# A change to a kernel

A Trainium2 kernel in raw Bass. Each change is traced through the code before it is run; then its result is given, and at the end why.

## The inputs

From the reference program:

~~~python
kernel_name = 'mk_xattn_seq_d4_seqx_r4_85a322'
~~~

The reference program's inputs, by name, type and shape:

~~~text
x: float32 [8, 112, 320]
ctx_2048: float32 [8, 375, 512]
fside_Bx4x4_0: float32 [8, 4, 4]
fside_S_0: float32 [112]
L0_xattn_to_q_w: float32 [320, 320]
L0_xattn_to_k_w: float32 [512, 320]
L0_xattn_to_v_w: float32 [512, 320]
L0_xattn_to_k_object_w: float32 [512, 320]
L0_xattn_to_v_object_w: float32 [512, 320]
L0_xattn_to_k_others_w: float32 [512, 320]
L0_xattn_to_v_others_w: float32 [512, 320]
L0_xattn_to_k_ip_w: float32 [512, 320]
L0_xattn_to_v_ip_w: float32 [512, 320]
L0_xattn_to_out_w: float32 [320, 320]
L0_xattn_to_out_b: float32 [320]
L1_xattn_w_q: float32 [320, 320]
L1_xattn_w_k: float32 [512, 320]
L1_xattn_w_v: float32 [512, 320]
L1_xattn_w_k_ip: float32 [512, 320]
L1_xattn_w_v_ip: float32 [512, 320]
L1_xattn_w_out: float32 [320, 320]
L1_xattn_b_out: float32 [320]
L2_xattn_Wq: float32 [320, 320]
L2_xattn_Wk: float32 [320, 512]
L2_xattn_Wv: float32 [320, 512]
L2_xattn_Wk_ip: float32 [320, 512]
L2_xattn_Wv_ip: float32 [320, 512]
L2_xattn_Wo: float32 [320, 320]
L2_xattn_bo: float32 [320]
L3_xattn_W_q: float32 [320, 320]
L3_xattn_W_k: float32 [512, 320]
L3_xattn_W_v: float32 [512, 320]
L3_xattn_W_k_ip: float32 [512, 320]
L3_xattn_W_v_ip: float32 [512, 320]
L3_xattn_W_out: float32 [320, 320]
L3_xattn_b_out: float32 [320]
~~~

## The kernel

This version passes the check below. Parts that the changes do not touch are left out, as marked.

~~~python
from contextlib import ExitStack
import concourse.bass as bass
from concourse import mybir
F32 = mybir.dt.float32
BF16 = mybir.dt.bfloat16
ACT = mybir.ActivationFunctionType
ALU = mybir.AluOpType
AX = mybir.AxisListType
B, SQ, C, T, CC = 8, 112, 320, 375, 512
H, D = 20, 16
SCALE = D ** -0.5
NEG = -10000.0
EPS = 1e-12
SEM_SCALE = 0.5
TXT = 77
MAIN = [367, 367, 375, 371]
SEGS = [[(0, TXT), (TXT, 367)], [(0, 367)], [(0, TXT), (TXT, 375)], [(0, 371)]]
# ... lines 18 to 20 left out
NT = 3
# ... lines 22 to 24 left out
LAYERS = 4
UNITS = LAYERS * B
GROUPS = 5
CHUNKS = GROUPS * NT
VW = 22
BURSTS = [(0, 1), (2, 3), (4,)]
ONE_COL, R_COL, N_COL = 16, 17, 21
# ... lines 32 to 35 left out
TWOS = H // 2
# ... lines 37 to 39 left out
L3 = 3 * B
# ... lines 41 to 55 left out
def rows_of(l, c):
    return min(128, MAIN[l] - 128 * c)
# ... lines 58 to 61 left out
def two_segments(u):
    return len(SEGS[layer(u)]) == 2
def left_nth(u):
    return sum(1 for v in range(u + 1) if two_segments(v) and v % 3 == u % 3)
def small_nth(u):
    return sum(1 for v in range(u + 1) if small_groups(v))
def burst_of(g):
# ... lines 69 to 74 stand in the diff
    return sum(small_groups(v) for v in range(u + 1))
def parts_of(u, p):
    kind, i = PIECES[layer(u)][p]
    return 3 if kind == "K" and i < 2 and len(SEGS[layer(u)]) == 2 else 2
def passes(n, count, columns=128):
    return count * 2 * max(n / 1200, columns / 1200 + 0.005)
def kv_us(u, p, part):
    l = layer(u)
    kind, i = PIECES[l][p]
    t0, t1 = SEGS[l][-1]
# ... lines 85 to 88 left out
    return passes(T - 128 * i if kind == "G" else C, 2)
def fractions(s):
    steps = []
    if s + 1 < UNITS:
# ... lines 93 to 105 left out
    if 0 <= s < UNITS:
        steps += [(0.10 + 0.80 * n / TWOS, "s", s, n) for n in range(TWOS)]
        steps.append((0.91, "M", s, 0))
    if 1 <= s <= UNITS:
        u = s - 1
        first, span = 0.14, 0.76
        steps += [(first + span * k / CHUNKS, "b", u, k) for k in range(CHUNKS)]
        for g in range(GROUPS):
            last = first + span * (3 * g + 2) / CHUNKS
            if layer(u) == 3 or g == BURSTS[burst_of(g)][-1]:
                steps.append((last + 0.055, "pv", u, g))
# ... lines 117 to 131 left out
class Plan:
# ... lines 133 to 136 left out
    def add(self, engine, kind, u, n, us, place, after, chain=None, lag=0.15, moves=None):
        key = (engine, kind, u, n)
        chain = (engine, chain or kind)
        after = [a for a in after if a is not None]
# ... lines 141 to 149 left out
        for key, (_, _, _, _, after) in self.steps.items():
# ... lines 151 to 203 left out
def make_plan():
    plan = Plan()
    add = plan.add
# ... lines 207 to 211 left out
        for fraction, kind, u, n in fractions(s):
            place[kind, u, n] = now + fraction * length
        now += length
    def pe(kind, u, n, us, after, lag=0.25):
        return add("PE", kind, u, n, us, place[kind, u, n], after,
                   "late" if kind in ("T", "R") else "values" if kind in ("n", "g") else None, lag)
    def follow(engine, kind, u, n, us, after, chain=None, lag=0.12, then=0.0, moves=None):
        base = max([place.get(a[1:], 0.0) if a[0] == "PE" or a not in plan.steps else plan.steps[a][3]
                    for a in after if a] + [0.0])
        return add(engine, kind, u, n, us, base + then, after, chain, lag, moves)
    def past(engine, kind, u, n=0):
        return (engine, kind, u, n) if (engine, kind, u, n) in plan.steps else None
# ... lines 224 to 226 left out
    def unit_front(u):
# ... lines 228 to 236 left out
        for p, (kind, i) in enumerate(PIECES[l]):
# ... lines 238 to 241 left out
            for part in range(parts_of(u, p)):
# ... lines 243 to 247 left out
                if part == 0:
                    first = last
# ... lines 250 to 255 left out
                three = follow("POOL", "k", u, p, 0.15 + wide / 520 + 0.2 * small_groups(u),
                               [two, past("DVE", "Xt", [0, 1, 1, 2][l]) if batch(u) == 0 and SMALL[l] else None])
# ... lines 258 to 298 left out
        if u == 0:
# ... lines 300 to 302 left out
            for kind, us, at, moves in (("left", 2.6, 30.0, 4.0), ("Sv", 1.2, 30.0, 5.4), ("x", 2.6, 30.0, 3.5), ("WO", 1.3, slots[1] + 20.0, 1.5)):
                add("SP", kind, 0, 0, us, at, [packs[-1], packed], "later", moves=moves)
        for n in range(TWOS):
            s = pe("s", u, n, 0.316, [packed, packs[n // 8], ring("s", u * TWOS + n - 1)])
            us = sum(0.15 + 2 * (t1 - t0) / 960 for t0, t1 in SEGS[l]) + 0.17 * (small_groups(u) > 0)
            top = follow("DVE", "s", u, n, us, [s] + ([past("PE", "M", u - 1), past("DVE", "m", u - 1),
                                                       past("DVE", "h2", u - 3)] if n == 0 else []))
        m = pe("M", u, 0, 0.12, [top, past("ACT", "M2", u - 1)])
        plan.takes[m] = "misc"
        one = follow("ACT", "M", u, 0, 0.3, [m, past("ACT", "M2", u - 1)])
# ... lines 313 to 316 left out
        if l < 2:
            shift = follow("DVE", "m", u, 0, 0.8 if l == 0 else 1.3, [top], then=0.5)
            power = follow("ACT", "m", u, 0, 0.36, [shift])
            follow("DVE", "e", u, 0, 1.2, [power, past_small("PE", "t", u)], "e")
    def ring(kind, n):
        if n < 0:
            return None
        if kind == "s":
            return ("DVE", "s", n // TWOS, n % TWOS)
        return ("ACT", "e", n // CHUNKS, n % CHUNKS)
# ... lines 327 to 330 left out
    def past_small(engine, kind, u):
        earlier = [w for w in range(u) if small_groups(w)]
        return past(engine, kind, earlier[-1]) if earlier else None
    def unit_back(u):
        l = layer(u)
        if l == 3:
            follow("POOL", "one", u, 0, 0.25, [past("DVE", "o3", u - 3, GROUPS - 1), past("PE", "pv", u - 3, GROUPS - 1)])
        else:
            follow("POOL", "one", u, 0, 0.25, [past("PE", "pv", u - 3, GROUPS - 1)])
        if small_groups(u):
            loaded = add("ACT", "l", u, 0, 0.45 * small_groups(u), slots[u + 1] + 8.0,
                         [past_small("POOL", "w", u), past("SP", "small", [0, 1, 1, 2][l]) if batch(u) == 0 else None,
                          ("PE", "s", u, TWOS - 1) if u < 2 else None], moves=0.7)
            ready = follow("POOL", "w", u, 0, 0.8, [loaded, past_small("PE", "P", u), ("POOL", "const", 0, 0)], then=6.0)
        values = [("ACT", "v", u, p) for p, (kind, _) in enumerate(PIECES[l]) if kind == "V"][-1]
# ... lines 346 to 352 stand in the diff
            if c == 0 and gn >= 0:
                freed = ("PE", "pv", gn // GROUPS, BURSTS[burst_of(gn % GROUPS)][-1]) if gn < L3 * GROUPS else \
                    ("DVE", "z", gn // GROUPS, NT * (gn % GROUPS) + 2)
            e = follow("ACT", "e", u, k, 0.58, [b, freed])
            burst = [g] if l == 3 else BURSTS[burst_of(g)]
# ... lines 358 to 388 stand in the diff
            copied = follow("ACT", "t", u, 0, 0.38, [t, past("PE", "T", u - 2)])
            plan.leaves[copied] = t
            p = pe("P", u, 0, 0.63 if small_groups(u) == 2 else 0.53, [copied, ready])
            plan.takes[p] = "misc"
            copied = follow("ACT", "P", u, 0, 0.45, [p, past_small("DVE", "A", u)])
            plan.leaves[copied] = p
            final = follow("DVE", "A", u, 0, 0.48, [copied, final])
        turned = pe("T", u, 0, 0.35, [final])
        plan.takes[turned] = "misc"
        pair = u // 2
        copied = follow("ACT", "T", u, 0, 0.48, [turned, past("PE", "R", pair - 1, 1)])
        plan.leaves[copied] = turned
        for part in range(2 if u % 2 else 0):
            out = pe("R", pair, part, [2.0, 1.14][part], [copied, past("SP", "WO", l)])
# ... lines 403 to 407 left out
    def setup(i):
        x = pe("X", i, 0, 2.4, [past("SP", "WS", i), past("SP", "small", i - 1)])
# ... lines 410 to 413 left out
        copied = follow("ACT", "X", i, 0, 0.5, [x, past("SP", "small", i - 1)])
# ... lines 415 to 424 left out
        if i < 2:
            add("SP", "WS", i + 1, 0, 1.3, place["X", i, 0] + (60.0 if i == 0 else 20.0), [x], moves=5.4)
        else:
            add("SP", "W", 1, 0, 1.3, place["X", i, 0] + 20.0, [x], moves=5.4)
        if i == 0:
            add("POOL", "rows", 2, 0, 1.0, place["X", i, 0] + 1.0, [x, ("POOL", "rows", 0, 0)], "rows", moves=0.5)
    setup(0)
    for u in range(UNITS):
# ... lines 433 to 438 left out
        if u == 7:
            norms = pe("N", 0, 0, 0.25, [("DVE", "mask", 0, 0), ("PE", "Q", 3, 1)])
            plan.takes[norms] = "misc"
            total = follow("DVE", "N", 0, 0, 0.4, [norms])
            plan.leaves[total] = norms
            root = follow("ACT", "N", 0, 0, 1.6, [total])
# ... lines 445 to 458 left out
ORDER, PLACES = make_plan()
TENSOR, SCALAR, VECTOR, POOL, SYNC = [ORDER[e] for e in ("PE", "ACT", "DVE", "POOL", "SP")]
def banks():
    bank, before, held = {}, {}, {}
    for _, kind, u, n in TENSOR:
# ... lines 464 to 468 left out
BANK, BEFORE = banks()
# ... lines 470 to 472 left out
def build(nc, ins, out_t):
    dram_vs = nc.dram_tensor("small_v", (B, 5, 4, C), F32, kind="Internal").ap()
    with ExitStack() as ctx:
        def sb(name, shape, dt=F32):
            return ctx.enter_context(nc.sbuf_tensor(name, shape, dt))
        def sem(name):
            return ctx.enter_context(nc.semaphore(name))
# ... lines 480 to 506 left out
        ZT = [sb(f"gp{k}", [128, NT, 4 * SQ]) for k in range(2)]
# ... lines 508 to 512 left out
        OTS = sb("o_heads", [128, GROUPS, 2, SQ])
# ... lines 514 to 522 left out
        QN = sb("sem_norm", [SQ, 3, H])
        QZ = sb("sem_sum", [SQ, H])
        QS = sb("sem", [SQ, H, 4])
# ... lines 526 to 543 left out
        ANY = sb("any_inside", [SQ, B])
# ... lines 545 to 551 left out
        NSEL = sb("norm_select", [128, VW])
        SEG = sb("segments", [4, T], BF16)
        def bank(name):
            return ctx.enter_context(nc.psum_tensor(name, [128, 512], F32))
        SB_ = ctx.enter_context(nc.psum_tensor("scores", [128, 2, 512], F32))
        ST = [bank("scores_t0"), bank("scores_t1")]
        KVB = [bank("kv0"), bank("kv1")]
        OT = bank("o_acc")
# ... lines 560 to 582 left out
        s_ready, s_used = sem("s_ready"), sem("s_used")
        m_ready, m1_ready, m2_ready, m_packed = sem("m_ready"), sem("m1_ready"), sem("m2_ready"), sem("m_packed")
        st_ready, exp_done, pv_done, ot_used = sem("st_ready"), sem("exp_done"), sem("pv_done"), sem("ot_used")
        gp_ready, z_ready = sem("gp_ready"), sem("z_ready")
        z_pair, z_summed, n_added, o_done = sem("z_pair"), sem("z_summed"), sem("n_added"), sem("o_done")
# ... lines 588 to 590 left out
        sq_ready, sq_done = sem("sq_ready"), sem("sq_done")
        o2_ready, h_used, o_ready = sem("o2_ready"), sem("h_used"), sem("o_ready")
        otf_ready, otf_copied, y_ready, x_ready = sem("otf_ready"), sem("otf_copied"), sem("y_ready"), sem("x_ready")
# ... lines 594 to 599 stand in the diff
            rows = QP[u % 3][D * r:D * r + D, :, :]
            if n == QORDER.index(part):
                if u > 2:
                    engine.wait_ge(st_ready, CHUNKS * (u - 2))
# ... lines 604 to 618 left out
        def pack_rows(engine, k, s):
            engine.dma_start(KP[k][PROWS:XROWS, :, :],
                         SEG[:, :].rearrange("p (o t) -> p o t", o=1).to_broadcast([4, H, T])).then_inc(s, 16)
        @block.sync
        def _(sp):
            def load_w(name, dst, s):
                sp.dma_start(dst[:, :, :], ins[name].rearrange("(k p) c -> p k c", p=128)).then_inc(s, 16)
            def load_third(name, dst, s):
                sp.dma_start(dst[:, 0:2, :], ins[name][0:256, :].rearrange("(k p) c -> p k c", p=128)).then_inc(s, 16)
                sp.dma_start(dst[64:128, 2, :], ins[name][256:C, :]).then_inc(s, 16)
# ... lines 629 to 657 left out
            def pack_k(u, i, r):
                rows, part = KP[u % 3][D * r:D * r + D, :, :], KPARTS[r]
                if r == 0:
                    if u > 2:
                        sp.wait_ge(st_ready, CHUNKS * (u - 2))
# ... lines 663 to 667 left out
                else:
                    b0 = second_half(layer(u))
                    sp.dma_start(rows[:, 16:H, 0:HALF], KC[2][0:64, part, 0:HALF]).then_inc(k_packed[1], 16)
                    sp.dma_start(rows[:, 16:H, HALF:T],
                                 KC[2][64:128, part, b0:b0 + T - HALF]).then_inc(k_packed[1], 16)
            def place_left(u):
                sp.wait_ge(vl_copied, layer(u) // 2 + 1)
                if u > 2:
                    sp.wait_ge(pv_done, len(BURSTS) * (u - 2))
# ... lines 677 to 718 left out
        def _(pe):
            mm = nc.tensor.matmul
# ... lines 721 to 749 left out
            def kv_bank_free(use):
# ... lines 751 to 753 left out
                if kind == "g":
                    pe.wait_ge(z_ready, CHUNKS * (u - L3) + n + 1)
# ... lines 756 to 759 left out
                elif what == "G":
                    pe.wait_ge(g_ready, 3 * (u - L3) + i + 1)
# ... lines 762 to 798 left out
            def kv_piece(u, p, part):
                l, ct = layer(u), CT[u % 2]
                kind, i = PIECES[l][p]
                dst = KVB[BANK["kv", u, p]]
# ... lines 803 to 813 left out
                if kind == "K" and i == 2:
# ... lines 815 to 820 left out
                    for at in range(len(order) // 2 * part, len(order) // 2 * (part + 1)):
                        which, k = order[at], order[:at].count(order[at])
                        w, lo, hi, p0, d0 = keys[which]
# ... lines 824 to 885 left out
            def scores(u, n):
# ... lines 887 to 892 left out
                if u or n:
                    pe.wait_ge(s_used, u * TWOS + n)
                for e in range(2):
                    h = 2 * n + e
                    last = mm(SB_[0:SQ, e, 0:T], QP[u % 3][0:PROWS, h, :], KP[u % 3][0:PROWS, h, :],
                              start=True, stop=True)
                last.then_inc(s_ready, 1)
            def maxima(u):
                pe.wait_ge(s_used, (u + 1) * TWOS)
                misc_free(("M", u, 0))
                nc.tensor.transpose(MI[0:2 * H, 0:SQ], MX[:, :], IDN[0:SQ, 0:SQ]).then_inc(m_ready, 1)
            def small_t(u):
                pe.wait_ge(ps_ready, small_nth(u))
                misc_free(("t", u, 0))
                for k, (lo, hi) in enumerate(small_rows(u)):
                    last = nc.tensor.transpose(MI[0:hi - lo, k * 128:k * 128 + SQ], SP_[:, lo:hi], IDN[0:SQ, 0:SQ])
                last.then_inc(pst_ready, 1)
            def small_values(u):
# ... lines 911 to 913 left out
                for k, (lo, hi) in enumerate(small_rows(u)):
                    c0, c1 = (0, C) if small_groups(u) == 1 else [(0, 256), (256, C)][k]
                    last = mm(MI[0:SQ, c0:c1], PST[u % 2][0:hi - lo, k, :], VB[0:hi - lo, c0:c1], start=True, stop=True)
                last.then_inc(psm_ready, 1)
            def back_scores(u, k):
                g, c = k // NT, k % NT
                if k == 0:
                    if u == 0:
                        pe.wait_ge(rows_in, 32)
                        pe.wait_ge(ks_ready, 1)
# ... lines 924 to 930 stand in the diff
                if n > 1:
                    pe.wait_ge(exp_done, n - 1)
                for j in range(4):
                    h = 4 * g + j
                    last = mm(ST[n % 2][0:r, j * SQ:(j + 1) * SQ],
# ... lines 936 to 938 left out
            def back_values(u, g):
                l = layer(u)
                ns = len(SEGS[l])
                burst = [g] if l == 3 else BURSTS[burst_of(g)]
                if burst[0] == 0:
# ... lines 944 to 947 left out
                    if l == 3:
                        pe.wait_ge(g_ready, 3 * (u - L3 + 1))
                if u or g > burst[-1] - burst[0]:
                    pe.wait_ge(ot_used, o_uses(u) + (g if l == 3 else burst_of(g)))
# ... lines 952 to 954 left out
                for nth, grp in enumerate(burst):
                    gn = u * GROUPS + grp
                    lo = 2 * SQ * nth
                    o0 = lo + (SQ if ns == 2 or l == 3 else 0)
                    pt = PT[gn % 3]
                    for c in range(NT):
                        pe.wait_ge(exp_done, gn * NT + c + 1)
                        r = rows_of(l, c)
                        if c == 0 and ns == 2:
                            for j in range(4):
                                mm(OT[32 * j:32 * j + VW, lo:lo + SQ], VT[u % 3][0:TXT, 4 * grp + j, :],
                                   pt[0:TXT, 0, j * SQ:(j + 1) * SQ], start=True, stop=True, tile_position=(0, 32 * j))
                        for j in range(4):
# ... lines 968 to 977 stand in the diff
                dst = KVB[BANK["g", u, k]]
                r = rows_of(3, i)
                kv_bank_free(("g", u, k))
                for j in range(i + 1):
                    rj = rows_of(3, j)
# ... lines 983 to 1008 stand in the diff
                pe.wait_ge(o_ready, u + 1)
                misc_free(("T", u, 0))
                for t, (c0, _) in enumerate(COLS):
# ... lines 1012 to 1024 left out
            for _, kind, u, n in TENSOR:
# ... lines 1026 to 1029 left out
                elif kind == "b":
                    back_scores(u, n)
                elif kind == "pv":
                    back_values(u, n)
# ... lines 1034 to 1040 stand in the diff
                    maxima(u)
                elif kind == "t":
                    small_t(u)
                elif kind == "H":
# ... lines 1045 to 1047 left out
                elif kind == "T":
# ... lines 1049 to 1060 left out
        def _(act):
            def copy(dst, src, scale=1.0):
                return nc.scalar.activation(dst, src, ACT.Copy, scale=scale)
# ... lines 1064 to 1075 left out
            def load_v(name, dst, s):
                act.dma_start(dst[:, :, :], ins[name].rearrange("(k p) c -> p k c", p=128)).then_inc(s, 16)
# ... lines 1078 to 1083 left out
            def setup_copy(i, n):
# ... lines 1085 to 1089 left out
                lo, hi = (0, 2 * rows) if i else (rows * n, rows * n + rows)
                copy(XS[lo:hi, :], (MI if i or n else ST[0])[lo:hi, 0:C]).then_inc(xs_copied, 1)
            def token_roots():
                flat_ipi = IPI[:, :, :].rearrange("p b n -> p (b n)")
                act.wait_ge(ip_summed, 1)
                nc.scalar.activation(flat_ipi, flat_ipi, ACT.Sqrt).then_inc(ip_sqrt, 1)
# ... lines 1096 to 1107 left out
            def v_copy(u, p):
# ... lines 1109 to 1111 left out
                if u - 3 >= L3:
                    act.wait_ge(n_added, GROUPS * (u - 2 - L3))
                elif u > 2:
                    act.wait_ge(pv_done, len(BURSTS) * (u - 2))
# ... lines 1116 to 1121 left out
                copy(VA[u % 3][0:r, i, :, 0:D], src[0:r, 0:C].rearrange("p (h c) -> p h c", h=H),
                     scale=IPM[0:r, 1:2] if i == 0 and len(SEGS[l]) == 2 else 1.0).then_inc(v_ready, 1)
# ... lines 1124 to 1134 left out
            def exponentials(u, k):
                gn, c = u * GROUPS + k // NT, k % NT
# ... lines 1137 to 1139 left out
                if c == 0 and before >= L3 * GROUPS:
                    act.wait_ge(z_ready, NT * (before + 1 - L3 * GROUPS))
                elif c == 0 and before >= 0:
                    act.wait_ge(pv_done, len(BURSTS) * (before // GROUPS) + burst_of(before % GROUPS) + 1)
                r = rows_of(layer(u), c)
                nc.scalar.activation(PT[gn % 3][0:r, c, :], ST[n % 2][0:r, 0:4 * SQ],
                                     ACT.Exp, scale=SCALE).then_inc(exp_done, 1)
# ... lines 1147 to 1151 left out
            def pack_m(u, part):
                if part == 0:
                    if u > 2:
                        act.wait_ge(st_ready, CHUNKS * (u - 2))
                act.wait_ge([m1_ready, m2_ready][part], u + 1)
                act.dma_start(QP[u % 3][PROWS + part:XROWS:2, :, :], MP[:, part, :]).then_inc(m_packed, 16)
            def small_exp(u):
                k = small_groups(u)
                act.wait_ge(sx_ready, small_nth(u))
                nc.scalar.activation(SE[:, 0:4 * k * H], SE[:, 0:4 * k * H], ACT.Exp,
                                     scale=SCALE if layer(u) == 0 else 1.0).then_inc(se_ready, 1)
            def small_t(u):
# ... lines 1164 to 1167 left out
                r = max(hi - lo for lo, hi in small_rows(u))
                copy(PST[u % 2][0:r, 0:k, :], MI[0:r, 0:128 * k]
                     .rearrange("p (k q) -> p k q", k=k)[:, :, 0:SQ]).then_inc(pst_copied, 1)
            def load_small_v(u):
# ... lines 1172 to 1178 left out
                v = dram_vs[batch(u), groups[0]:groups[-1] + 1].rearrange("(o g) n c -> o (g n) c", o=1)
                if len(groups) == 2:
                    act.dma_start(VR[:, 0:256], v[:, :, 0:256].to_broadcast([16, 8, 256])).then_inc(vr_in, 16)
# ... lines 1182 to 1187 stand in the diff
                act.dma_start(out_t[b:b + 2, 128 * part:128 * part + 128, :].rearrange("b p q -> p b q"),
                              XT[:, part, b:b + 2, :]).then_inc(stored, 16)
                if part == 0:
                    for e in range(2):
                        act.dma_start(out_t[b + e, 256:C, :], XT[64 * e:64 * e + 64, 2, b + e, :]).then_inc(stored, 16)
            for _, kind, u, n in SCALAR:
# ... lines 1194 to 1216 left out
                    pack_m(u, int(kind[1]) - 1)
                elif kind == "m" and layer(u) < 2:
                    small_exp(u)
# ... lines 1220 to 1227 stand in the diff
                    act.wait_ge(psm_ready, small_nth(u))
                    if small_nth(u) > 1:
                        act.wait_ge(o_ready, max(w for w in range(u) if small_groups(w)) + 1)
                    copy(OSM[:, :], MI[0:SQ, 0:C]).then_inc(psm_copied, 1)
                elif kind == "T":
# ... lines 1233 to 1247 left out
        def _(dve):
            v = nc.vector
            steps = [0]
            def step(instruction):
                steps[0] += 1
                instruction.then_inc(dve_step, 1)
                dve.wait_ge(dve_step, steps[0])
            step(v.memset(OT[:, :], 0.0))
            step(v.memset(MX[:, :], 0.0))
            step(v.memset(NSEL[:, :], 0.0))
            step(v.memset(NSEL[:, N_COL:N_COL + 1], 1.0))
            step(v.memset(ONES[:, :], 1.0))
# ... lines 1260 to 1264 left out
            def box_mask():
                dve.wait_ge(const_in, 16 * CONSTS)
                edges = [(0, 0, ALU.is_le), (1, 1, ALU.is_le), (2, 0, ALU.is_ge), (3, 1, ALU.is_ge)]
                for k, (edge, axis, op) in enumerate(edges):
                    step(v.tensor_scalar(IN[:, k, :, :], BB[:, :, :, edge], GXY[:, axis:axis + 1], None, op))
# ... lines 1270 to 1291 left out
            def token_norms():
                flat_ipi = IPI[:, :, :].rearrange("p b n -> p (b n)")
                dve.wait_ge(ip_ready, 1)
                v.tensor_reduce(flat_ipi, MI[0:SQ, 0:NCK * 32].rearrange("p (k n) -> p n k", k=NCK),
                                AX.X, ALU.add).then_inc(ip_summed, 1)
# ... lines 1297 to 1309 left out
            def gram(u, p):
# ... lines 1311 to 1314 left out
                if u - 3 >= L3:
                    dve.wait_ge(n_added, GROUPS * (u - 2 - L3))
                elif u > 2:
                    dve.wait_ge(pv_done, len(BURSTS) * (u - 2))
# ... lines 1319 to 1334 left out
            def max_of(u, n):
# ... lines 1336 to 1342 left out
                dve.wait_ge(s_ready, u * TWOS + n + 1)
# ... lines 1344 to 1353 left out
                last.then_inc(s_used, 1)
# ... lines 1355 to 1368 left out
            def small_norm(u):
# ... lines 1370 to 1373 left out
                step(v.tensor_reduce(SS[:, 0:m], softmaxes(u, SE), AX.X, ALU.add))
                step(v.reciprocal(SR[:, 0:m], SS[:, 0:m]))
# ... lines 1376 to 1380 left out
            def small_front(u):
                dve.wait_ge(s_used, (u + 1) * TWOS)
                if layer(u) == 1:
                    for g in range(2):
                        part = SM[:, :].rearrange("p (h g n) -> p g h n", h=H, g=2)[:, g, :, :]
                        step(v.scalar_tensor_tensor(
                            part, part, SCALE,
                            MSK[:, batch(u), g, :].rearrange("p (o n) -> p o n", o=1).to_broadcast([SQ, H, 4]),
                            ALU.mult, ALU.add))
                small_shift(u, SM)
            def times_probs(u, k):
                g, i = k // NT, k % NT
                gn = u * GROUPS + g
                n = (u - L3) * CHUNKS + k
                r = rows_of(3, i)
                dve.wait_ge(gp_ready, n + 1)
                if i == 0 and gn - 2 >= L3 * GROUPS:
                    dve.wait_ge(n_added, gn - 1 - L3 * GROUPS)
                v.tensor_tensor(ZT[gn % 2][0:r, i, :], KVB[BANK["g", u, k]][0:r, 0:4 * SQ],
                                PT[gn % 3][0:r, i, :], ALU.mult).then_inc(z_ready, 1)
            def copy_out(u, g):
                ns = len(SEGS[layer(u)])
                if g == (0 if layer(u) == 3 else BURSTS[0][-1]) and u:
                    dve.wait_ge(o2_ready, u)
                if layer(u) < 3:
                    groups = BURSTS[burst_of(g)]
                    dve.wait_ge(pv_done, u * len(BURSTS) + burst_of(g) + 1)
                    v.tensor_copy(OTS[:, groups[0]:g + 1, 0:ns, :], OT[:, 0:4 * SQ].rearrange(
# ... lines 1409 to 1452 stand in the diff
                last.then_inc(h_used, 1)
                dve.wait_ge(h_used, u + 1)
                if ns == 2:
                    last = v.tensor_tensor(OS[:, :], OS[:, :], O2[:, :], ALU.add)
                    if small_groups(u):
                        step(last)
# ... lines 1459 to 1462 left out
            def add_small(u):
                dve.wait_ge(psm_copied, small_nth(u))
                v.tensor_tensor(OS[:, :], OSM[:, :], OS[:, :], ALU.add).then_inc(o_ready, 1)
            def semantic(u):
                dve.wait_ge(sq_done, u - L3 + 1)
                step(v.scalar_tensor_tensor(QN[:, 1, :], QZ[:, :], EPS, QN[:, 0, :], ALU.mult, ALU.max))
                step(v.reciprocal(QN[:, 2, :], QN[:, 1, :]))
                step(v.tensor_tensor(QS[:, :, :], QS[:, :, :], QN[:, 2, :].rearrange("p (h o) -> p h o", o=1)
                                     .to_broadcast([SQ, H, 4]), ALU.mult))
                step(v.scalar_tensor_tensor(QS[:, :, :], QS[:, :, :], SEM_SCALE,
                                            IPI[:, batch(u), :].rearrange("p (o n) -> p o n", o=1)
                                            .to_broadcast([SQ, H, 4]), ALU.mult, ALU.mult))
                step(v.scalar_tensor_tensor(QS[:, :, :], SM3[u % 3][:, :].rearrange("p (h n) -> p h n", n=4), SCALE,
                                            QS[:, :, :], ALU.mult, ALU.add))
                small_shift(u, QS[:, :, :].rearrange("p h n -> p (h n)"))
            def result(pair, part):
# ... lines 1479 to 1483 left out
                last = v.scalar_tensor_tensor(x, MI[:, 0:WIDE], BIAS[:, l, part:part + 1], x, ALU.add, ALU.add)
                for e in range(0 if part else 2):
                    p0 = 64 * e
                    x = XT[p0:p0 + 64, 2, b + e, :]
                    last = v.scalar_tensor_tensor(x, MI[p0:p0 + 64, WIDE:WIDE + SQ],
                                                  (BIAS3 if e else BIAS)[p0:p0 + 64, l, 2:3], x, ALU.add, ALU.add)
                last.then_inc(x_ready, 1)
            for _, kind, u, n in VECTOR:
# ... lines 1492 to 1505 left out
                elif kind == "o3":
                    last_norms(u)
                elif kind == "M":
                    maxima(u)
                elif kind == "m" and layer(u) < 2:
                    small_front(u)
                elif kind == "e" and layer(u) < 2:
# ... lines 1513 to 1518 stand in the diff
                    small_norm(u)
                elif kind == "A":
                    add_small(u)
# ... lines 1522 to 1534 left out
        def _(pool):
# ... lines 1536 to 1540 left out
            for k in range(3):
                g_.memset(VA[k][:, :, :, R_COL:VW], 0.0)
                g_.memset(VT[k][:, :, R_COL:VW], 0.0)
                g_.memset(VT[k][:, :, ONE_COL:ONE_COL + 1], 1.0)
                last = g_.memset(VA[k][:, 1:NT, :, ONE_COL:ONE_COL + 1], 1.0)
# ... lines 1546 to 1559 left out
            def ones(u):
                if u - 3 >= L3:
                    pool.wait_ge(n_added, GROUPS * (u - 2 - L3))
                elif u > 2:
                    pool.wait_ge(pv_done, len(BURSTS) * (u - 2))
                col = 1 if len(SEGS[layer(u)]) == 2 else 0
                marks = IPM[:, col:col + 1].rearrange("p (o i) -> p o i", o=1).to_broadcast([128, H, 1])
                g_.tensor_tensor(VA[u % 3][:, 0, :, ONE_COL:ONE_COL + 1], marks, marks, ALU.mult).then_inc(ones_ready, 1)
            def mask_small_v(u):
                if small_groups(u):
# ... lines 1570 to 1575 left out
                        g_.tensor_tensor(VB[:, 0:256], VR[:, 0:256], HM[:, 0:256], ALU.mult)
                        last = g_.tensor_tensor(VB[0:32, 256:C], VR[0:32, 256:C], HM[0:32, 256:C], ALU.mult)
                    else:
                        last = g_.tensor_tensor(VB[0:4 * H, :], VR[0:4 * H, :], HM1[:, :], ALU.mult)
# ... lines 1580 to 1586 stand in the diff
                pool.wait_ge(z_ready, NT * nth + i + 1)
                if i == 2:
                    pool.wait_ge(z_pair, nth + 1)
                zt = ZT[gn % 2]
                g_.tensor_tensor(zt[0:r, 0, :], zt[0:r, 0, :], zt[0:r, i, :], ALU.add) \
                    .then_inc(z_pair if i == 1 else z_summed, 1)
            for _, kind, u, n in POOL:
# ... lines 1594 to 1612 left out
def kernel(**inputs):
# ... lines 1614 to 1619 left out
    order0 = list(range(TXT)) + list(range(TXT + 8, T)) + list(range(TXT, TXT + 8))
    small = list(range(TXT, TXT + 8)) + list(range(T - 8, T))
# ... lines 1622 to 1641 left out
    heads = [range(0, 16, 2), range(1, 16, 2), range(16, H)]
# ... lines 1643 to 1672 left out
~~~

## The check

Each version is built for the chip and then run in the instruction-level simulator with its race detector on. The run must end, and the outputs must be finite and agree with the reference within bounds. A version can fail by a data race, a semaphore race, a deadlock, NaN or inf, wrong values, a read of memory that it has not written, or a refusal by the build. The simulator fills memory that was never written with NaN and refuses most reads of bytes that still belong to an earlier tile.

## Change 1, to the kernel above

~~~diff
--- before.py
+++ after.py
@@ -69,6 +69,10 @@
     return [g in groups for groups in BURSTS].index(True)
 def small_rows(u):
     return [(0, 128), (128, 8 * H)] if small_groups(u) == 2 else [(0, 4 * H)]
+def very_last(gn):
+    return gn == UNITS * GROUPS - 1
+def past_scores(u):
+    return u >= UNITS - 2
 def o_uses(u):
     return min(u, L3) * len(BURSTS) + max(0, u - L3) * (GROUPS + 1)
 def small_dmas(u):
@@ -346,7 +350,7 @@
         for k in range(CHUNKS):
             g, c = k // NT, k % NT
             b = pe("b", u, k, 0.21, [("ACT", "M2", u, 0), ring("b", u * CHUNKS + k - 2),
-                                     past("DVE", "H", u - 1) if k == 0 else None,
+                                     past("DVE", "H", u - 1) if k == 0 and not past_scores(u - 1) else None,
                                      ("DVE", "Xt", 0, 0) if u == 0 and k == 0 else None])
             gn = u * GROUPS + g - 3
             freed = None
@@ -358,31 +362,37 @@
             if c < NT - 1 or g < burst[-1]:
                 continue
             before = past("DVE", "o", u, burst[0] - 1) if burst[0] else past("DVE", "o3" if layer(max(u - 1, 0)) == 3 else "o", u - 1, GROUPS - 1)
-            norms = past("POOL", "z", u, NT * g - 1) if l == 3 else None
-            pv = pe("pv", u, g, len(burst) * (0.57 + 0.19 * (len(SEGS[l]) - 1)) + 0.19 * (l == 3 and g > 0),
+            norms = ("POOL", "z", u, NT * g - NT - 1) if l == 3 and g > 1 else None
+            pv = pe("pv", u, g, len(burst) * (0.57 + 0.19 * (len(SEGS[l]) - 1)) + 0.19 * (l == 3 and g > 1),
                     [e, values, ("POOL", "one", u, 0), before, norms, ("SP", "vl", u, 0) if two_segments(u) else None, ("DVE", "G", u, len(PIECES[3]) - 1) if l == 3 else None])
             follow("DVE", "o", u, g, 0.45 + 0.12 * len(SEGS[l]) * (len(burst) - 1), [pv, past("PE", "H", u - 1)], "o")
             if l == 3:
                 for i in range(NT):
-                    y = pe("g", u, NT * g + i, 0.76 * (i + 1),
-                           [pv, past("DVE", "o" if g > 1 else "o3", u if g > 1 else u - 1, g - 1 if g > 1 else GROUPS - 1)])
+                    summed = ("DVE", "o", u, g) if g > 1 else past("DVE", "o3", u - 1, GROUPS - 1)
+                    y = pe("g", u, NT * g + i, 0.76 * (i + 1), [pv, summed if g < 2 else None])
                     plan.takes[y] = "kv"
                     product = follow("DVE", "z", u, NT * g + i, 0.68,
-                                     [y, past("DVE", "o" if g > 1 else "o3", u if g > 1 else u - 1, g - 1 if g > 1 else GROUPS - 1)])
+                                     [y, summed])
                     plan.leaves[product] = y
-                    if i:
+                    if i == 2 and very_last(u * GROUPS + g):
+                        ends = [total, product]
+                    elif i:
                         total = follow("POOL", "z", u, NT * g + i, 1.2, [product])
+                        ends = [total]
         last = ("DVE", "o", u, GROUPS - 1)
         if l == 3:
-            n = pe("n", u, GROUPS - 1, 0.2, [total, last])
-            last = follow("DVE", "o3", u, GROUPS - 1, 0.5, [n], "o")
-        heads = pe("H", u, 0, 0.56 * len(SEGS[l]), [last, e])
-        final = follow("DVE", "H", u, 0, [3.4, 1.6, 3.4, 2.6][l], [heads, past("PE", "T", u - 1)])
+            n = pe("n", u, GROUPS - 1, 0.4, ends + [last])
+            last = follow("DVE", "o3", u, GROUPS - 1, 0.7, [n], "o")
+        heads = pe("H", u, 0, 0.56 * len(SEGS[l]), [last, e] + ([("DVE", "s", UNITS - 1, TWOS - 1), ("DVE", "H", u - 1, 0)]
+                                                                if past_scores(u) else []))
         if l == 3:
-            root = follow("ACT", "sq", u, 0, 2.9, [heads], then=0.5)
-            shift = follow("DVE", "h2", u, 0, 2.5, [root, final])
+            columns = follow("DVE", "h1", u, 0, 0.9, [heads])
+            root = follow("ACT", "sq", u, 0, 2.9 if u < UNITS - 1 else 0.4, [columns])
+            shift = follow("DVE", "h2", u, 0, 2.5, [root], then=0.5)
             power = follow("ACT", "m3", u, 0, 0.3, [shift])
-            follow("DVE", "h3", u, 0, 1.3, [power, past_small("PE", "t", u)], "e")
+            last = follow("DVE", "h3", u, 0, 1.3, [power, past_small("PE", "t", u)], "e")
+        final = follow("DVE", "H", u, 0, [3.4, 1.6, 3.4, 1.8][l],
+                       [heads, past("PE", "T", u - 1), last if u == UNITS - 1 else None])
         if small_groups(u):
             t = pe("t", u, 0, 0.25, [("DVE", "h3" if l == 3 else "e", u, 0), past("PE", "T", u - 2)])
             plan.takes[t] = "misc"
@@ -594,6 +604,10 @@
         stored = sem("stored")
         dve_step = sem("dve_step")
         block = ctx.enter_context(nc.Block())
+        def heads_banks(u, s):
+            if past_scores(u):
+                return SB_[0:SQ, 0, :], SB_[0:SQ, 1, :]
+            return [ST[0], OT][s][0:SQ, :], ST[1][0:SQ, :]
         def pack_q(engine, u, n):
             part = QORDER[n]
             r = [r for r in range(len(QPARTS)) if QPARTS[r] == part][n - QORDER.index(part)]
@@ -924,7 +938,7 @@
                     elif u == 2:
                         pe.wait_ge(rows2_in, 16)
                     pe.wait_ge(m_packed, 32 * (u + 1))
-                    if u:
+                    if u and not past_scores(u - 1):
                         pe.wait_ge(h_used, u)
                 n = u * CHUNKS + k
                 r = rows_of(layer(u), c)
@@ -968,10 +982,9 @@
                             last = mm(OT[32 * j:32 * j + VW, o0:o0 + SQ], VA[u % 3][0:r, c, 4 * grp + j, :],
                                       pt[0:r, c, j * SQ:(j + 1) * SQ], start=(c == 0), stop=(c == 2),
                                       tile_position=(0, 32 * j))
-                if l == 3 and g:
-                    norm(u, g - 1)
-                else:
-                    last.then_inc(o_done if l == 3 else pv_done, 1)
+                if l == 3 and g > 1:
+                    last = norm(u, g - 2, 0)
+                last.then_inc(o_done if l == 3 else pv_done, 1)
             def gram(u, k):
                 g, i = k // NT, k % NT
                 gn = u * GROUPS + g
@@ -983,26 +996,41 @@
                     m = mm(dst[0:r, 0:4 * SQ], GM[u % 3][j][0:rj, 128 * (i - j):128 * (i - j) + r],
                            PT[gn % 3][0:rj, j, :], start=(j == 0), stop=(j == i))
                 m.then_inc(gp_ready, 1)
-            def norm(u, g):
+            def norm(u, g, lo):
                 gn = u * GROUPS + g
                 nth = gn - L3 * GROUPS
-                pe.wait_ge(z_summed, nth + 1)
-                if g == GROUPS - 1:
-                    pe.wait_ge(ot_used, o_uses(u + 1) - 1)
+                if very_last(gn):
+                    pe.wait_ge(z_pair, nth + 1)
+                    pe.wait_ge(z_ready, NT * nth + NT)
+                else:
+                    pe.wait_ge(z_summed, nth + 1)
                 for j in range(4):
-                    m = mm(OT[32 * j:32 * j + VW, 0:SQ], NSEL[:, :],
-                           ZT[gn % 2][:, 0, j * SQ:(j + 1) * SQ], start=True, stop=True, tile_position=(0, 32 * j))
-                m.then_inc(o_done, 1)
+                    m = mm(OT[32 * j:32 * j + VW, lo:lo + SQ], NSEL[:, :],
+                           ZT[gn % 2][:, 0, j * SQ:(j + 1) * SQ], start=True, stop=not very_last(gn),
+                           tile_position=(0, 32 * j))
+                    if very_last(gn):
+                        r = rows_of(3, 2)
+                        m = mm(OT[32 * j:32 * j + VW, lo:lo + SQ], NSEL[0:r, :],
+                               ZT[gn % 2][0:r, 2, j * SQ:(j + 1) * SQ], start=False, stop=True, tile_position=(0, 32 * j))
+                return m
+            def last_norms(u):
+                pe.wait_ge(ot_used, o_uses(u + 1) - 1)
+                norm(u, GROUPS - 2, 0)
+                norm(u, GROUPS - 1, SQ).then_inc(o_done, 1)
             def final_heads(u):
                 l = layer(u)
                 pe.wait_ge(ot_used, o_uses(u + 1))
                 if l == 3:
                     pe.wait_ge(n_added, (u + 1 - L3) * GROUPS)
-                pe.wait_ge(exp_done, (u + 1) * CHUNKS)
+                if past_scores(u):
+                    pe.wait_ge(s_used, UNITS * TWOS)
+                    pe.wait_ge(h_used, u)
+                else:
+                    pe.wait_ge(exp_done, (u + 1) * CHUNKS)
                 for s in range(len(SEGS[l])):
                     for g in range(GROUPS):
-                        dst = ST[1][0:SQ, s * 128:s * 128 + 128] if g == 4 else \
-                            [ST[0], OT][s][0:SQ, g * 128:g * 128 + 128]
+                        first, second = heads_banks(u, s)
+                        dst = second[:, s * 128:s * 128 + 128] if g == 4 else first[:, g * 128:g * 128 + 128]
                         last = nc.tensor.transpose(dst, OTS[:, g, s, :], IDN[:, :])
                 last.then_inc(o2_ready, 1)
             def final_transpose(u):
@@ -1034,7 +1062,7 @@
                 elif kind == "g":
                     gram(u, n)
                 elif kind == "n":
-                    norm(u, n)
+                    last_norms(u)
                 elif kind == "Q":
                     queries(u, n)
                 elif kind == "M":
@@ -1182,6 +1210,13 @@
                     act.dma_start(VR[0:32, 256:C], v[:, :, 256:C].to_broadcast([4, 8, 64])).then_inc(vr_in, 16)
                 else:
                     act.dma_start(VR[0:4 * H, :], v.to_broadcast([H, 4, C])).then_inc(vr_in, 16)
+            def semantic_norm(u):
+                if u == UNITS - 1:
+                    nc.scalar.activation(ANY[:, 0:1], ANY[:, 0:1], ACT.Sqrt)
+                act.wait_ge(sq_ready, 2 * (u - L3) + 2)
+                nc.scalar.activation(QN[:, 0, :], QN[:, 0, :], ACT.Sqrt).then_inc(sq_done, 1)
+                if u == UNITS - 1:
+                    nc.scalar.activation(ANY[:, 1:2], ANY[:, 1:2], ACT.Exp)
             def store(pair, part):
                 b = batch(2 * pair)
                 act.wait_ge(x_ready, 2 * pair + part + 1)
@@ -1220,8 +1255,7 @@
                 elif kind == "m3" and layer(u) == 3:
                     small_exp(u)
                 elif kind == "sq" and layer(u) == 3:
-                    act.wait_ge(sq_ready, 2 * (u - L3) + 2)
-                    nc.scalar.activation(QN[:, 0, :], QN[:, 0, :], ACT.Sqrt).then_inc(sq_done, 1)
+                    semantic_norm(u)
                 elif kind == "t":
                     small_t(u)
                 elif kind == "P":
@@ -1409,44 +1443,50 @@
                         "p (g s q) -> p g s q", g=2, s=2)[:, 0:len(groups), 0:ns, :]).then_inc(ot_used, 1)
                     return
                 dve.wait_ge(o_done, o_uses(u) + g + 1 - o_uses(L3))
-                flat = OTS[:, :, :, :].rearrange("p g s q -> p (g s q)")
-                lo = min(g, 1)
-                v.tensor_copy(flat[:, (2 * g - lo) * SQ:(2 * g + 1) * SQ], OT[:, (1 - lo) * SQ:2 * SQ]).then_inc(ot_used, 1)
-                if g:
-                    dve.wait_ge(ot_used, o_uses(u) + g + 1)
-                    add_norms(u, g - 1, OTS[:, g - 1, 1, :]).then_inc(n_added, 1)
-            def add_norms(u, g, norms):
-                return v.tensor_tensor(OTS[:, g, 0, :], norms, OTS[:, g, 0, :], ALU.add)
+                places = OTS[:, :, :, :].rearrange("p g s q -> p (g s) q")
+                if g < 2:
+                    v.tensor_copy(places[:, 2 * g, :], OT[:, SQ:2 * SQ]).then_inc(ot_used, 1)
+                    return
+                v.tensor_copy(places[:, 2 * g - 3:2 * g + 1:3, :],
+                              OT[:, 0:2 * SQ].rearrange("p (k q) -> p k q", k=2)).then_inc(ot_used, 1)
+                dve.wait_ge(ot_used, o_uses(u) + g + 1)
+                add_norms(u, g - 2)
+            def add_norms(u, g):
+                v.tensor_tensor(OTS[:, g, 0, :], OTS[:, g, 1, :], OTS[:, g, 0, :], ALU.add).then_inc(n_added, 1)
             def last_norms(u):
                 dve.wait_ge(o_done, o_uses(u + 1) - o_uses(L3))
-                v.tensor_copy(OTS[:, GROUPS - 1, 1, :], OT[:, 0:SQ]).then_inc(ot_used, 1)
+                v.tensor_copy(OTS[:, GROUPS - 2:GROUPS, 1, :],
+                              OT[:, 0:2 * SQ].rearrange("p (k q) -> p k q", k=2)).then_inc(ot_used, 1)
                 dve.wait_ge(ot_used, o_uses(u + 1))
-                add_norms(u, GROUPS - 1, OTS[:, GROUPS - 1, 1, :]).then_inc(n_added, 1)
-            def of_heads(s, lo, hi):
-                return [([ST[0], OT][s][0:SQ, 0:512].rearrange("p (h c) -> p h c", c=32)[:, :, lo:hi], 0, 16),
-                        (ST[1][0:SQ, s * 128:s * 128 + 128].rearrange("p (h c) -> p h c", c=32)[:, :, lo:hi], 16, H)]
+                for g in (GROUPS - 2, GROUPS - 1):
+                    add_norms(u, g)
+            def of_heads(u, s, lo, hi):
+                first, second = heads_banks(u, s)
+                return [(first[:, 0:512].rearrange("p (h c) -> p h c", c=32)[:, :, lo:hi], 0, 16),
+                        (second[:, s * 128:s * 128 + 128].rearrange("p (h c) -> p h c", c=32)[:, :, lo:hi], 16, H)]
+            def semantic_columns(u):
+                dve.wait_ge(o2_ready, u + 1)
+                for src_, h0, h1 in of_heads(u, 0, N_COL, N_COL + 1):
+                    v.tensor_scalar(QN[:, 0, h0:h1].rearrange("p (h o) -> p h o", o=1), src_, 0.0,
+                                    None, ALU.max).then_inc(sq_ready, 1)
+                for src_, h0, h1 in of_heads(u, 0, ONE_COL, ONE_COL + 1):
+                    v.tensor_copy(QZ[:, h0:h1].rearrange("p (h o) -> p h o", o=1), src_)
+                for src_, h0, h1 in of_heads(u, 0, R_COL, R_COL + 4):
+                    last = v.tensor_copy(QS[:, h0:h1, :], src_)
+                step(last)
             def final(u):
                 l = layer(u)
                 ns = len(SEGS[l])
                 dve.wait_ge(o2_ready, u + 1)
                 if u:
                     dve.wait_ge(otf_ready, u)
-                if l == 3:
-                    for src_, h0, h1 in of_heads(0, N_COL, N_COL + 1):
-                        v.tensor_scalar(QN[:, 0, h0:h1].rearrange("p (h o) -> p h o", o=1), src_, 0.0,
-                                        None, ALU.max).then_inc(sq_ready, 1)
-                    for src_, h0, h1 in of_heads(0, ONE_COL, ONE_COL + 1):
-                        v.tensor_copy(QZ[:, h0:h1].rearrange("p (h o) -> p h o", o=1), src_)
-                    for src_, h0, h1 in of_heads(0, R_COL, R_COL + 4):
-                        last = v.tensor_copy(QS[:, h0:h1, :], src_)
-                    step(last)
                 for s in range(ns):
-                    for src_, h0, h1 in of_heads(s, ONE_COL, ONE_COL + 1):
+                    for src_, h0, h1 in of_heads(u, s, ONE_COL, ONE_COL + 1):
                         last = v.reciprocal(ZR[:, s, h0:h1].rearrange("p (h o) -> p h o", o=1), src_)
                         step(last)
                 for s in range(ns):
                     dst = [OS, O2][s]
-                    for src_, h0, h1 in of_heads(s, 0, D):
+                    for src_, h0, h1 in of_heads(u, s, 0, D):
                         last = v.tensor_tensor(dst[:, h0 * D:h1 * D].rearrange("p (h c) -> p h c", c=D), src_,
                                                ZR[:, s, h0:h1].rearrange("p (h o) -> p h o", o=1)
                                                .to_broadcast([SQ, h1 - h0, D]), ALU.mult)
@@ -1513,6 +1553,8 @@
                     small_norm(u)
                 elif kind == "H":
                     final(u)
+                elif kind == "h1":
+                    semantic_columns(u)
                 elif kind == "h2" and layer(u) == 3:
                     semantic(u)
                 elif kind == "h3" and layer(u) == 3:
@@ -1580,7 +1622,7 @@
                     last.then_inc(vb_ready, 1)
             def sum_products(u, k):
                 gn, i = u * GROUPS + k // NT, k % NT
-                if i == 0:
+                if i == 0 or i == 2 and very_last(gn):
                     return
                 r = rows_of(3, i)
                 nth = gn - L3 * GROUPS
~~~

### Trace

**Step 1. Hunks in order.**
- `very_last` (gn 159) and `past_scores` (u 30, 31) are new.
- The plan for `b` drops the H(u-1) edge at u = 31. Norms move two groups behind; the final pool sum is dropped; `h1` is split from `H`; `H` of unit 31 follows `h3`.
- `heads_banks` selects `SB_` for u ≥ 30, else `ST`/`OT`.
- `back_scores` drops the `h_used` wait at u = 31.
- `back_values`, `norm` and `last_norms` change `OT` columns 0:SQ and SQ:2SQ, `o_done`, `z_pair`, `z_ready`.
- `final_heads` gets new banks and waits.
- ACT `semantic_norm` adds two activations on `ANY`.
- DVE changes `copy_out`, `add_norms`, `last_norms`, `of_heads`, `semantic_columns`, `final`.
- POOL `sum_products` returns early for the last i = 2.

**Step 2. `o_done` and `ot_used` counts.** A layer 3 unit makes five `pv` increments plus one in `last_norms`: 6, which is `GROUPS + 1`. For u = 24, `o_uses` is 72. `copy_out` waits for `o_done` 1..5 and the DVE `last_norms` for 6. `ot_used` goes 73..77 from the copies and 78 from `last_norms`. PE `last_norms` waits for `o_uses(25) - 1` = 77, so `copy_out(4)` has read `OT` before it is overwritten. `final_heads` waits for 78. For u = 31 the last values are `o_done` 48 and `ot_used` 120. All agree.

**Step 3. Do the norms land in the right slots?** For g = 2, `pv` writes columns SQ:2SQ (`o0 = lo + SQ`) and `norm(u, 0, 0)` writes 0:SQ. `places[:, 2*g-3:2*g+1:3, :]` takes 1 and 4, that is (group 0, s 1) and (group 2, s 0). For g = 4 it takes 5 and 8: (2,1) and (4,0). The two halves of `OT` map in that order. Groups 3 and 4 come in `last_norms` through `OTS[:, 3:5, 1, :]`. The adds wait for `ot_used` at 72+g+1 or 78, which covers the older copies they read. Every group is added once, and `n_added` grows by 3 + 2 = 5.

**Step 4. `OT` has_written.** The norm's `start=True` clears the bits of its bank and quadrant while the values group in SQ:2SQ is complete. The Trainium skill's PSUM page says only bits are cleared, not data, so the finished values stay. In the last norm, each j issues start True then start False on the same columns with nothing between on that quadrant. That accumulates correctly.

**Step 5. `ZT` with only two slots.** `times_probs` for group g waits for `n_added >= gn - 1 - 120`. Unit 24: g = 2 wants 1, and that increment is in `copy_out(2)`. Could DVE hold z(2) ahead of o(2) and hang? The plan's `summed = ("DVE", "o", u, g) if g > 1` puts o first. g = 3 wants 2, from `copy_out(3)`; g = 4 wants 3. Unit 25, g = 0 wants 4 and g = 1 wants 5, both from `last_norms(24)`, and the `o3` edge covers them. `n_added` follows the PE norm through `o_done`, so the slot's reader is done.

**Step 6. Can `pv(g)` block on its norm?** `norm(u, g-2)` waits for `z_summed >= nth + 1`. The plan names `("POOL", "z", u, 3g - 4)`: k = 2, 5, 8 for g = 2, 3, 4, each the i = 2 sum of group g-2. That sum needs DVE z(g-2), whose copy needs pv(g-2) and, for group 0, also `o2_ready` from H(u-1), both earlier on PE. No cycle. Freeing `PT` also holds: `z_ready` follows `gram`, issued after `pv` on PE.

**Step 7. The very last group.** nth = 39. `z_pair >= 40`: one increment per group at i = 1. `z_ready >= 120`: eight units times 15. POOL skips i = 2 in both plan and function, so slice 2 stays as the third product. The extra matmul reads rows 0:115 (371 - 256), exactly the rows written; slice 0 has 128 rows. `ends = [total, product]` names i = 1's sum and i = 2's product. `z_summed` of 40 is no longer asked for by the printed `norm`.

**Step 8. Heads in `SB_`.** `scores` of unit 31 is the last writer; `s_used >= 320` says DVE has read all of it. Does H(30) before s(31) deadlock? The edge `("DVE", "s", 31, 9)` places PE's H(30) after them. Those scores wait for packs gated by `st_ready` 15·29 = 435, from unit 28, so there is no loop. H(31) waits for `h_used >= 31`, which final(30) gives. Each destination is inside one bank: 4·128 = 512 columns in the first, and s·128 up to 256 in the second. Dropping the `exp_done` wait is harmless since `ST` is not touched.

**Step 9. Dropped wait in `back_scores` at u = 31.** `ST` was last used for heads by unit 29, and b(30) still waits for `h_used >= 30`. Between units, `exp_done >= n - 1` guards both `ST` banks. For `OTS`, `copy_out(31, 0)` waits for `o2_ready >= 31`. Closed.

**Step 10. Can `h1` run after `H` in units 24 to 29?** `h_used` comes only from `final`, and b(u+1) would overwrite `ST` while `semantic_columns` still read it. The code has no edge h1 → H except in unit 31. Both follow `heads`; `h1` has base place of heads, while `final` has that or later through T(u-1), and `h1` is added first. The ordering lines of `Plan` are left out. By places, `h1` is not later than `H`, and its inputs are a subset, so the expected order is the safe one. A small risk stays open.

**Step 11. Semantic chain.** `semantic_columns` makes two `sq_ready` increments; ACT waits for 2(u-24)+2, then signals `sq_done`. `QN`, `QZ`, `QS` are then read in h2 after `step(last)` and `sq_done`. h2 carries `then=0.5`, so H of ordinary units falls before it. In unit 31, H follows h3, and nothing in t, P or h3 needs H; `A` takes `final` afterwards. `A` alone signals `o_ready` if small groups exist.

**Step 12. `ANY`.** ACT rewrites columns 0 and 1 in place, out of reach of any printed value path. Its writers and readers are in left-out lines. The name and the mask suggest a setup value of 0 or 1, for which Sqrt and Exp are finite. By unit 31 ACT has waited on many DVE signals coming after setup. A reader late in layer 3 is not printed; `semantic` uses `IPI`.

**Step 13. Operands.** PSUM reads take one PSUM tensor per DVE instruction, written as float32 into SBUF. `add_norms` reads two SBUF operands from partition 0. No illegal form appears.

**Step 14. Weighing.** No printed line yields a certain fault. The remaining doubts are the planner's order of `h1` against `H`, and `ANY`. The riskiest new access is the heads written into `SB_`, closed by `pe.wait_ge(s_used, UNITS * TWOS)` with `pe.wait_ge(h_used, u)`. The forecast is a pass, with a data race as the likeliest alternative.

Verdict before the run: it passes the check (chance of passing: 80 in 100).

### Result

The version passed the check. It also gave the right result on a Trainium2 chip.

## Why change 1 passed

A near version failed with a data race:

~~~text
RaceCondition: Single-core race (core 0)
READ(any_inside) without proper synchronization with prior op WRITE(any_inside) which is Activation instruction #1162, but this READ is only synchronized with Activation instructions through #1161.
Prior Instruction I-14217 : ACT Activation out=[dt.float32@any_inside_set:[[8, 112], [1, 1]]] in=[dt.float32@any_inside_set:[[8, 112], [1, 1]], 0, 1, 0] func=ActivationFunctionType.Sqrt 
Current Instruction I-14220 : ACT Activation out=[dt.float32@any_inside_set:[[8, 112], [1, 1]]] in=[dt.float32@any_inside_set:[[8, 112], [1, 1]], 0, 1, 0] func=ActivationFunctionType.Exp 
~~~

From that version to this one:

~~~diff
--- before.py
+++ after.py
@@ -1217,5 +1217,5 @@
                 nc.scalar.activation(QN[:, 0, :], QN[:, 0, :], ACT.Sqrt).then_inc(sq_done, 1)
                 if u == UNITS - 1:
-                    nc.scalar.activation(ANY[:, 0:1], ANY[:, 0:1], ACT.Exp)
+                    nc.scalar.activation(ANY[:, 1:2], ANY[:, 1:2], ACT.Exp)
             def store(pair, part):
                 b = batch(2 * pair)
~~~

The easiest place to break is `semantic_norm`. In unit 31 it issues a Sqrt on `ANY[:, 0:1]`, then the Sqrt on `QN`, then an Exp, all on the ScalarE queue.

The only wait between them is `act.wait_ge(sq_ready, 2 * (u - L3) + 2)`. DVE raises that semaphore, and nothing DVE has waited for by then covers the first Sqrt, so it says nothing about the first Sqrt having finished. The `ANY` Sqrt increments nothing, and ACT never waits on its own `sq_done` here.

The near version ran the Exp on `ANY[:, 0:1]` as well. Its message names exactly that pair: the READ of `any_inside` by I-14220 (Exp) against the WRITE by I-14217 (Sqrt). Both cover `[[8, 112], [1, 1]]`, and the read is synchronized only through #1161 while the write is #1162.

The passing line, `nc.scalar.activation(ANY[:, 1:2], ANY[:, 1:2], ACT.Exp)`, touches another column, so the two share no bytes and need no order. The rule comes from the message: on ScalarE, issue order does not order one activation's read after another's write.

The results are not used in any printed line. The pair likely serves only to load the Sqrt and Exp tables early, which the Trainium skill's ScalarE page prices at about 2.7 µs per switch.

The other large move, the heads into `SB_`, is held by `pe.wait_ge(s_used, UNITS * TWOS)` and `pe.wait_ge(h_used, u)`.

The trace in hindsight. The forecast was right. Steps 2, 5, 7 and 8 decided it: their semaphore counts, such as 120, 48, 40 and 320, recount correctly.

Step 8 is false in one figure, "`s·128` up to 256": only units 30 and 31 use `SB_`, both layer 3 with one segment, so `s` is 0 and the second bank is written in columns 0 to 127.

Step 12 missed the real danger. It noted columns 0 and 1 but asked only about other users of `ANY`, not whether the two activations overlap each other. Its initial values and late readers rested on left-out lines and a guess; step 10 rested on left-out planner lines. The pass settles both doubts for this build's order in the simulator.

To carry over. When a change adds throwaway activations that only warm a table, compare their operands with each other: two on one engine that share bytes the first one writes, with neither a wait that covers the first one's completion nor an explicit drain between them, are a race to the checker even if nobody uses the value.
